# A change to a kernel

A Trainium2 kernel in raw Bass. Each change is traced through the code before it is run; then its result is given, and at the end why.

## The kernel

This version passes the check below. Parts that the changes do not touch are left out, as marked.

~~~python
import concourse.bass as bass
from concourse import mybir
from contextlib import ExitStack
import math
def xattn_moe_kernel(nc, x, ctx, mask, w_q, b_q, w_k, b_k, w_v, b_v, w_o, b_o,
                     w_p, sim, temp, w1, b1, w2, b2, out):
    f32, bf16, i32, u32 = mybir.dt.float32, mybir.dt.bfloat16, mybir.dt.int32, mybir.dt.uint32
    ALU, ACT, AX = mybir.AluOpType, mybir.ActivationFunctionType, mybir.AxisListType
    NB, S, D = x.shape
    SK = ctx.shape[1]
    NE, _, F = w1.shape
    H = 16
# ... lines 13 to 15 left out
    NTOK = NB * S
    NP = NB // 2
    TOPK = 2
# ... lines 19 to 28 left out
    PART = NB * 3 // 4
    N_TILES = (NTOK * TOPK + NE * (P - 1)) // P
    FULL_TILES = -(-(PART * S * TOPK - NE * (P - 1)) // P)
    PART_DONE = (PART * S * TOPK + NE * (P - 1)) // P
    PART_TILES = [FULL_TILES, N_TILES - FULL_TILES]
    ROW = 132
    SKIP = 1 << 20
    RING = 2
    FRING = 8
    N_CONSTS = 16
    N_ZEROS = 3
    AHEAD = 3
    DRAINED = 20
# ... lines 42 to 47 stand in the diff
    assert (NE - 1) * FC < 32
    lists = nc.dram_tensor("lists", (NE * REGION, ROW), f32, kind="Internal").ap()
    results = nc.dram_tensor("results", (TOPK * NTOK, D), f32, kind="Internal").ap()
    est = ExitStack()
    with est:
        def sb(name, shape, dt=f32):
            return est.enter_context(nc.sbuf_tensor(name, shape, dt))
        def sem(name):
            return est.enter_context(nc.semaphore(name))
        identf = sb("identf", [P, P])
        identb = sb("identb", [P, P], bf16)
# ... lines 59 to 66 left out
        dests = sb("dests", [P, NB, TOPK], i32)
# ... lines 68 to 122 left out
        x2 = sb("x2", [P, NB, D])
        rows = sb("rows", [P, RING, 2, TOPK, ROW])
# ... lines 125 to 130 left out
        diff = sb("diff", [P, NB])
        ohs = sb("ohs", [P, 2, TOPK, NE])
# ... lines 133 to 135 left out
        prod = sb("prod", [P, 2 * TOPK, NE])
        slots = sb("slots", [P, RING, 2 * TOPK], i32)
# ... lines 138 to 158 left out
        didx = sb("didx", [P, FRING], i32)
# ... lines 160 to 163 left out
        expd = sb("expd", [P, NB])
        den = sb("den", [P, NB])
        p1 = sb("p1", [P, NB])
        p2 = sb("p2", [P, NB])
        xt = sb("xt", [P, FRING, ROW])
        w1c = sb("w1c", [P, 2, F])
        xtT = sb("xtT", [P, 2, P])
        h = sb("h", [P, 2, F])
        hT = sb("hT", [P, 2, F])
        eo = sb("eo", [P, FRING, D])
        CH = 4
# ... lines 175 to 181 stand in the diff
        ps_t = est.enter_context(nc.psum_tensor("ps_t", [P, 2, 512], f32))
        ps_x = est.enter_context(nc.psum_tensor("ps_x", [P, 512], f32))
        ps_o = est.enter_context(nc.psum_tensor("ps_o", [P, 512], f32))
        tabs = [[bank[:, 512 - (n + 1) * PTT:512 - n * PTT] for n in range(3)] for bank in (ps_s[:, 0, :], ps_o)]
        assert HG * SK <= 512 - 3 * PTT
        l_w, l_sim, l_bqk, l_mask, l_rows, l_ffn = (
            sem(n) for n in ("l_w", "l_sim", "l_bqk", "l_mask", "l_rows", "l_ffn"))
        consts, filled, prefilled = sem("consts"), sem("filled"), sem("prefilled")
        wt_done, wt_copied, wpt_copied, simt_copied = (sem(n) for n in ("wt_done", "wt_copied", "wpt_copied", "simt_copied"))
        sim_sqd, sim_inv, sim_dir, simt_done, wgp_done, wgp_copied = (
            sem(n) for n in ("sim_sqd", "sim_inv", "sim_dir", "simt_done", "wgp_done", "wgp_copied"))
        mask_step, mask_ready, bvo_done, bo_ready = sem("mask_step"), sem("mask_ready"), sem("bvo_done"), sem("bo_ready")
        zeroed, itemp, headmask4_ready, bqs_ready = (sem(n) for n in ("zeroed", "itemp", "headmask4_ready", "bqs_ready"))
        x_loaded = [sem(f"x_loaded{r}") for r in range(RING)]
        c_loaded = [sem(f"c_loaded{r}") for r in range(RING)]
        scattered = [sem(f"scattered{r}") for r in range(RING)]
        names = ("bn1 ln1 bn2 ln2 var1 var2 n2_ready rs1 rs2 rn_ready xn_ready xb_ready xT_done xT_ready q_done q_ready cT_done cT_ready k_done k_ready "
                 "kbd_ready v_done v_ready s_done maxA max23 subA sub2 expA exp2 exp3 t0_done t1_done t2_done t3_done "
                 "t0_ready t1_ready t2_ready t3_ready sums_ready rec_ready recx_ready recT_done recT_ready av_done cx_ready "
                 "o_done x2_ready xn2_ready dest_ready xn2T_done xn2T_ready g_done sq_ready dots_ready "
                 "gv_ready top_ready idx_ready diff_ready ohs_ready sel_ready selmid_ready selsum_ready "
                 "rank_done rk_ready prod_ready slot_ready").split()
        E = {n: sem(n) for n in names}
# ... lines 205 to 222 stand in the diff
            assert known(b) or b.min_val >= 0
            if known(b):
                b = min(b, n - 1)
            if not known(b) or b >= 0:
                eng.wait_ge(s, b + 1)
        def after_b(eng, s, b):
            after(eng, s, b, NB)
        def after_tile(eng, s, j):
            after(eng, s, j, N_TILES)
        def settled(eng):
            eng.nop(nofuse=True)
        def after_dma(eng, ring, b, r, n=16):
            assert known(b) or b.min_val >= r
            if not known(b) or b >= 0:
                eng.wait_ge(ring[r], (b - r) * (n // len(ring)) + n)
        def steps(eng, step, first, last, lo, hi, body=RING, between=None):
            n = (hi - lo + 1) // body * body
            for i in range(first, lo + 1):
                if between is not None:
                    between(i)
                if i < lo:
                    step(i, i)
            with eng.Fori(lo, lo + n - body + 1, body) as i0:
                for u in range(body):
                    step(i0 + u, lo + u)
            for i in range(lo + n, last + 1):
                step(i, i)
        def has(i, k, n=NP):
            return not known(i) or 0 <= i + k < n
# ... lines 252 to 255 left out
        def _(sp):
            def step(J, m):
                r = m % RING
                if has(J, 0):
                    after(sp, E["xn_ready"], J - RING)
                    after(sp, E["xb_ready"], J - RING)
                    sp.dma_start(xin[:, r, :, :], (x[2 * J:2 * J + 2, :, :] if known(J) else x[bass.ds(J * 2, 2), :, :]
                                                   ).rearrange("a s d -> s a d")).then_inc(x_loaded[r], 16)
                    after(sp, E["cT_done"], J - RING)
                    sp.dma_start(cin[0:SK, r, :, :], (ctx[2 * J:2 * J + 2, :, :] if known(J) else ctx[bass.ds(J * 2, 2), :, :]
                                                      ).rearrange("a s d -> s a d")).then_inc(c_loaded[r], 16)
            step(0, 0)
            sp.dma_start(wnat[:, 1, :], w_k).then_inc(l_w, 16)
            sp.dma_start(wnat[:, 0, :], w_q).then_inc(l_w, 16)
            sp.dma_start(simn[:, :], sim).then_inc(l_sim, 16)
            sp.dma_start(b1n[:, :], b1.rearrange("e (c f) -> (e c) f", f=P)).then_inc(l_sim, 16)
            sp.dma_start(maski[:, :], mask.rearrange("a b q k -> (a b q) k")).then_inc(l_mask, 16)
            step(1, 1)
            sp.dma_start(w1s[:, :].rearrange("p (e f) -> p e f", e=NE), w1.rearrange("e d f -> d e f")).then_inc(l_ffn, 16)
            sp.dma_start(w2s[:, :].rearrange("p (e c d) -> p e c d", e=NE, c=FC),
                          w2.rearrange("e (c p) d -> p e c d", p=P)).then_inc(l_ffn, 16)
            sp.dma_start(b2s[:, :], b2.rearrange("e d -> (e d)").partition_broadcast(P)).then_inc(l_ffn, 16)
            steps(sp, step, RING, NP - 1, RING, NP - 1)
            sp.wait_ge(filled, 1)
            for e in range(NE):
                sp.dma_start(lists[e * REGION:e * REGION + P, :], fill[:, :]).then_inc(prefilled, 16)
            def rows_are_there(part, batches):
                for r in range(RING):
                    sp.wait_ge(scattered[r], batches // (2 * RING) * 16 * 2 * TOPK)
                sp.wait_ge(rows_ready, part + 1)
            sp.wait_ge(prefilled, 16 * NE)
# ... lines 287 to 294 stand in the diff
            early = PART_TILES[0] // FRING * FRING
            steps(sp, load_tile, 0, early - 1, FRING, early - 1, FRING)
            rows_are_there(1, NB)
            res = results.rearrange("(k c t p) d -> c k p t d", k=TOPK, t=CH, p=P)
            def all_returned(tiles):
                for r in range(FRING):
# ... lines 301 to 307 stand in the diff
            for j in range(late, max(N_TILES, late + PART // CH)):
                if j < N_TILES:
                    load_tile(j, j)
                if j < late + PART // CH:
                    load_results(j - late)
# ... lines 313 to 323 stand in the diff
            nc.gpsimd.memset(identf[:, :], 0.0).then_inc(consts, 1)
            nc.gpsimd.memset(onesb[:, :], 1.0).then_inc(consts, 1)
            nc.gpsimd.memset(headmask[:, :], 1.0).then_inc(consts, 1)
            nc.gpsimd.memset(neghalf[:, :], -0.5).then_inc(consts, 1)
            nc.gpsimd.memset(fill[:, :], 0.0).then_inc(consts, 1)
            nc.gpsimd.memset(selsum[:, 0, 0, :], 0.0).then_inc(consts, 1)
            pool.wait_ge(consts, 6)
            nc.gpsimd.affine_select(out=identf[:, :], in_=identf[:, :], compare_op=ALU.not_equal, fill=1.0, base=0,
                                    pattern=[[-1, P]], channel_multiplier=1).then_inc(consts, 1)
            nc.gpsimd.affine_select(out=headmask[:, :], in_=headmask[:, :], compare_op=ALU.is_ge, fill=0.0, base=0,
                                    pattern=[[-DH, H]], channel_multiplier=1).then_inc(consts, 1)
# ... lines 335 to 342 left out
            nc.gpsimd.iota(starts[:, 2, :, :], [[0, 2], [F, NE]], base=0, channel_multiplier=0,
                           allow_small_or_imprecise_dtypes=True).then_inc(consts, 1)
            nc.gpsimd.iota(list_base[:, :, :], [[0, 2], [REGION, NE]], base=P, channel_multiplier=0,
                           allow_small_or_imprecise_dtypes=True).then_inc(consts, 1)
            nc.gpsimd.iota(iota_p[:, :], [[1, 1]], base=0, channel_multiplier=1,
                           allow_small_or_imprecise_dtypes=True).then_inc(consts, 1)
            nc.gpsimd.iota(dests[:, :, :], [[P, NB], [NTOK, TOPK]], base=0, channel_multiplier=1).then_inc(consts, 1)
            nc.gpsimd.iota(fill[:, D:D + 1].bitcast(i32), [[1, 1]], base=SKIP, channel_multiplier=0).then_inc(filled, 1)
            pool.wait_ge(consts, N_CONSTS)
            pool.dma_start(bo_row[:, :], b_o.partition_broadcast(P)).then_inc(l_rows, 16)
# ... lines 353 to 365 stand in the diff
                r = m % RING
                after_dma(pool, scattered, J - RING, r, 16 * 2 * TOPK)
                settled(pool)
                nc.gpsimd.tensor_copy(rows[:, r, :, :, D:D + 1].rearrange("p s k o -> p (s k o)").bitcast(i32), pair(dests, J)
                                      ).then_inc(E["dest_ready"], 1)
            def similarity():
                pool.wait_ge(sim_sqd, 1)
                nc.gpsimd.tensor_scalar(sim_n2[:, 1:2], sim_n2[:, 0:1], NORM_EPS2, 1.0, ALU.max, ALU.mult).then_inc(sim_inv, 1)
                pool.wait_ge(sim_inv, 1)
                nc.gpsimd.tensor_tensor(sim_n2[:, 2:3], sim_n2[:, 1:2], neghalf[0:NE, :], ALU.pow).then_inc(sim_inv, 1)
                pool.wait_ge(sim_inv, 2)
                pool.wait_ge(itemp, 1)
                nc.gpsimd.tensor_tensor(sim_n2[:, 3:4], sim_n2[:, 2:3], invtemp[0:NE, :], ALU.mult).then_inc(sim_inv, 1)
            def first_power(J, m):
# ... lines 380 to 383 left out
                nc.gpsimd.tensor_scalar(ve1[:, :], mv1[:, r, :, 1], LN_EPS, 1.0, ALU.add, ALU.mult).then_inc(E["var1"], 1)
# ... lines 385 to 387 left out
            def second_power(J, m):
# ... lines 389 to 392 left out
                nc.gpsimd.tensor_scalar(ve2[:, :], mv2[:, r, :, 1], LN_EPS, 1.0, ALU.add, ALU.mult).then_inc(E["var2"], 1)
# ... lines 394 to 396 left out
            def gate_power(J, m):
# ... lines 398 to 401 left out
                nc.gpsimd.tensor_scalar(n2c[:, :], n2[:, r, :], NORM_EPS2, 1.0, ALU.max, ALU.mult).then_inc(E["n2_ready"], 1)
# ... lines 403 to 405 left out
            def first_norm(J, m):
# ... lines 407 to 410 left out
                for s in range(2):
                    last = nc.gpsimd.tensor_scalar(xn[:, s, :], xin[:, r, s, :], mv1[:, r, s, 0:1], rstd1[:, r, s:s + 1],
                                                   ALU.subtract, ALU.mult)
                last.then_inc(E["xn_ready"], 1)
            def residual_start(J, m):
                r = m % 2
                after_dma(pool, x_loaded, J, r)
                nc.gpsimd.tensor_tensor(pair(x2, J).rearrange("p (a n) -> p a n", a=2), xin[:, r, :, :],
                                        bo[:, :].unsqueeze(1).to_broadcast([P, 2, D]), ALU.add).then_inc(E["xb_ready"], 1)
            def keys_by_head(J, m):
                after(pool, E["k_ready"], J)
                after_b(pool, E["s_done"], J * 2 - 3)
                nc.gpsimd.tensor_tensor(kbd[:, m % 2, :, :, :], kT[:, :, :].unsqueeze(2).to_broadcast([P, 2, HG, SK]),
                                        headmask4[:, :].unsqueeze(1).unsqueeze(3).to_broadcast([P, 2, HG, SK]), ALU.mult
                                        ).then_inc(E["kbd_ready"], 1)
            def step(J, m):
# ... lines 427 to 439 left out
                if has(J, -2, NP - 2):
                    scatter(J - 2, m - 2, 1)
                if has(J, -1, NP - 1):
                    gate_power(J - 1, m - 1)
                if has(J, -2, NP - 2):
                    scatter(J - 2, m - 2, 0)
                if has(J, -1, NP - 2):
                    destinations(J - 1, m - 1)
                if has(J, 0):
                    second_power(J, m)
# ... lines 450 to 461 stand in the diff
                nc.gpsimd.indirect_dma_start(results, bass.IndirectOffsetOnAxis(ap=didx[:, r:r + 1], axis=0),
                                             eo[:, r, :], None, bounds_check=TOPK * NTOK - 1, oob_is_err=False
                                             ).then_inc(returned[r], 16)
# ... lines 465 to 484 stand in the diff
                for b in mine:
                    nc.gpsimd.tensor_tensor(x2[:, b, :], ys[:, c, 0, b % CH, :], x2[:, b, :], ALU.add).then_inc(pool_sum1, 1)
                for b in mine:
                    pool.wait_ge(pool_sum1, summed_before(b + 1, True))
                    nc.gpsimd.tensor_tensor(x2[:, b, :], ys[:, c, 1, b % CH, :], x2[:, b, :], ALU.add).then_inc(pool_sum2, 1)
        @block.tensor
        def _(pe):
            pe.wait_ge(l_w, 16 * 5)
            pe.wait_ge(consts, N_CONSTS)
            for n in range(4):
# ... lines 495 to 513 left out
            def scores(J, m, s):
# ... lines 515 to 518 left out
                for g in range(G):
                    rws = slice(g * QR, (g + 1) * QR)
# ... lines 521 to 578 left out
            def turn_context(J, m):
                r = m % 2
                after_dma(pe, c_loaded, J, r)
# ... lines 582 to 607 left out
            def step(J, m):
# ... lines 609 to 621 left out
                if known(J - 1) and J - 1 == PART // 2 + 3:
                    after_b(pe, E["subA"], 2 * (J - 1) - 1)
                    count_rows(PART // 2 - 1, ps_s[:, 0, 512 - NE:512])
# ... lines 625 to 651 left out
                if known(J - 2) and J - 2 == NP - 1:
                    after_b(pe, E["subA"], NB - 1)
# ... lines 654 to 746 left out
            steps(pe, step, 1, 17, 6, 14)
# ... lines 748 to 750 left out
            def tile(j, m):
                if has(j, 2, N_TILES):
                    r, q = m % 2, (m + 2) % FRING
                    after_dma(pe, xt_loaded, j + 2, q)
                    after_tile(pe, FE["xtT_ready"], j)
                    nc.tensor.transpose(ps_u[r][:, 0:P], xt[:, q, 0:D], identf[:, :]).then_inc(FE["xtT_done"], 1)
                if has(j, 1, N_TILES):
                    r = (m + 1) % 2
                    after_tile(pe, FE["xtT_ready"], j + 1)
                    after_tile(pe, FE["w1c_ready"], j + 1)
                    after_tile(pe, FE["h_ready"], j - 1)
# ... lines 762 to 764 left out
                    last.then_inc(FE["up_done"], 1)
                if has(j, -1, N_TILES):
# ... lines 767 to 770 left out
                    after_tile(pe, FE["act_ready"], j - 1)
                    after_tile(pe, FE["eo_ready"], b - 2)
# ... lines 773 to 775 left out
                    last.then_inc(FE["down_done"], 1)
            def between(j):
# ... lines 778 to 787 left out
                elif j == DRAINED - 1:
                    after(pe, E["rk_ready"], NP - 1)
                    count_rows(NP - 1, ps_x[:, 0:NE])
                elif j == DRAINED + 8:
                    after(pe, E["xn2T_ready"], NP - 1)
                    tables(1)
                elif j == DRAINED + 11:
                    pe.wait_ge(tab_ready, 5)
            steps(pe, tile, -2, N_TILES, DRAINED + 11, N_TILES - 3, FRING, between)
        @block.scalar
        def _(act):
# ... lines 799 to 804 left out
            nc.scalar.activation(warm[:, :], neghalf[:, :], ACT.Exp)
# ... lines 806 to 831 left out
            def exp_first(J, s):
                p = pr[:, s, 0:HA, :].rearrange("p h k -> p (h k)")
                after_b(act, E["subA"], J * 2 + s)
                nc.scalar.activation(p, p, ACT.Exp).then_inc(E["expA"], 1)
            def exp_second(J, s):
                p = pr[:, s, HA:HB, :].rearrange("p h k -> p (h k)")
                after_b(act, E["sub2"], J * 2 + s)
                nc.scalar.activation(p, p, ACT.Exp).then_inc(E["exp2"], 1)
            def exp_last(J, m, s):
# ... lines 841 to 846 left out
                for hd in range(HB, H):
                    last = nc.scalar.activation(pr[:, s, hd, :], ps_s[:, 3, (hd - HB) * SK:(hd - HB + 1) * SK], ACT.Exp,
# ... lines 849 to 928 left out
                if has(J, -2, NP - 1):
                    turned(J - 2)
                if has(J, -1):
                    probs_out(J - 1, 1, 2)
                if has(J, -1):
                    sums_out(J - 1)
            act.wait_ge(zeroed, N_ZEROS)
            act.wait_ge(bqs_ready, 1)
            step(-1, -1)
            act.wait_ge(wt_done, 2)
# ... lines 939 to 944 stand in the diff
                r = m % 2
                if has(j, 2, N_TILES):
                    b = j + 2
                    e = act.value_load(tab_w[0:1, b:b + 1] if known(b) else tab_w[0:1, bass.ds(b, 1)],
                                       min_val=0, max_val=(NE - 1) * F)
                    after_tile(act, FE["up_done"], j)
                    settled(act)
                    nc.scalar.activation(w1c[:, r, :], w1s[:, bass.ds(e, F)], ACT.Copy).then_inc(FE["w1c_ready"], 1)
                if has(j, 0, N_TILES):
                    after_tile(act, FE["h_ready"], j)
                    after_tile(act, FE["down_done"], j - 2)
                    nc.scalar.activation(hT[:, r, :], h[:, r, :], ACT.Gelu).then_inc(FE["act_ready"], 1)
            def between(j):
                if j == 4:
                    turned(NP - 1)
                elif j == 8:
                    gated(NP - 1, NP - 1)
                elif j == DRAINED + 11:
# ... lines 963 to 977 stand in the diff
            nc.vector.memset(ones16[:, :], 1.0).then_inc(zeroed, 1)
            nc.vector.memset(rows[:, :, :, :, :], 0.0).then_inc(zeroed, 1)
            dve.wait_ge(zeroed, N_ZEROS)
            dve.wait_ge(consts, N_CONSTS)
            nc.vector.tensor_reduce(headmask4[:, :], headmask[:, :].rearrange("p (g j) -> p j g", g=G), AX.X, ALU.add
                                    ).then_inc(headmask4_ready, 1)
            dve.wait_ge(l_bqk, 16 * 3)
            nc.vector.tensor_scalar(bqs[:, :], bq[:, :], SCALE, None, ALU.mult).then_inc(bqs_ready, 1)
            def bank(n, nb=1):
                return ps_s[:, n:n + nb, 0:HG * SK].rearrange("p n (h k) -> p n h k", k=SK)
# ... lines 988 to 994 left out
            def less_maximum(J, s, n):
# ... lines 996 to 1000 left out
                hd = slice(n * HG, (n + nb) * HG)
                nc.vector.tensor_tensor(pr[:, s, hd, :].rearrange("p (n h) k -> p n h k", h=HG), bank(n, nb),
                                        grouped(mx[:, s, hd]).unsqueeze(3).to_broadcast([P, nb, HG, SK]),
                                        ALU.add).then_inc(E["subA" if n == 0 else "sub2"], 1)
            def sum_most(J, m, s):
                after_b(dve, E["exp2"], J * 2 + s)
                nc.vector.tensor_reduce(sums[:, m % 2, s, 0:HB], pr[:, s, 0:HB, :], AX.X, ALU.add).then_inc(E["sums_ready"], 1)
            def reciprocals(J, m):
                after_b(dve, E["sums_ready"], J * 2 + 1)
                after_b(dve, E["exp3"], J * 2 + 1)
                nc.vector.reciprocal(rec[:, :], sums[:, m % 2, :, :].rearrange("p s h -> p (s h)")).then_inc(E["rec_ready"], 1)
# ... lines 1012 to 1016 left out
            def context(J):
# ... lines 1018 to 1020 left out
                nc.vector.tensor_tensor(cxT[:, :], ps_o[:, 0:256], recT[:, :], ALU.mult).then_inc(E["cx_ready"], 1)
            def residual(J):
                after(dve, E["o_done"], J)
                after(dve, E["xb_ready"], J)
                nc.vector.tensor_tensor(pair(x2, J), ps_o[:, 256:512], pair(x2, J), ALU.add).then_inc(E["x2_ready"], 1)
            def at(ap, b):
                return ap[:, b, :] if known(b) else ap[:, bass.ds(b, 1), :].rearrange("p a n -> p (a n)")
            def second_stats(J):
# ... lines 1029 to 1031 left out
                for s in range(2):
                    last = nc.vector.bn_stats(st2[:, s, :], at(x2, J * 2 + s))
# ... lines 1034 to 1041 left out
            def first_stats(J, m):
                after_dma(dve, x_loaded, J, m % RING)
# ... lines 1044 to 1055 left out
            def second_norm(J, m):
# ... lines 1057 to 1059 left out
                after_dma(dve, scattered, J - RING, m % RING, 16 * 2 * TOPK)
                for s in range(2):
                    last = nc.vector.tensor_scalar(rows[:, m % RING, s, :, 0:D], at(x2, J * 2 + s).unsqueeze(1).to_broadcast([P, TOPK, D]),
                                                   mv2[:, r, s, 0:1], rstd2[:, r, s:s + 1], ALU.subtract, ALU.mult)
                last.then_inc(E["xn2_ready"], 1)
            def gates(J, m):
# ... lines 1066 to 1068 left out
                for s in range(2):
                    last = nc.vector.tensor_scalar(gv[:, s, :], dots[:, s, :], rn[:, r, s:s + 1], MASKED, ALU.mult, ALU.max)
# ... lines 1071 to 1077 left out
            def best_places(J):
# ... lines 1079 to 1083 left out
                dcol = diff[:, 2 * J:2 * J + 2] if known(J) else diff[:, bass.ds(J * 2, 2)]
                nc.vector.tensor_tensor(dcol, top8[:, :, 1], top8[:, :, 0], ALU.subtract).then_inc(E["diff_ready"], 1)
            def one_hots(J):
                after(dve, E["idx_ready"], J)
                nc.vector.tensor_tensor(ohs[:, :, :, :], iota_e[:, 0:NE].unsqueeze(1).unsqueeze(1).to_broadcast([P, 2, TOPK, NE]),
                                        idx8[:, :, 0:TOPK].unsqueeze(3).to_broadcast([P, 2, TOPK, NE]), ALU.is_equal
                                        ).then_inc(E["ohs_ready"], 1)
            def chosen(J):
                after(dve, E["ohs_ready"], J)
                after(dve, E["rank_done"], J - 1)
                nc.vector.tensor_tensor(sel[:, :, :], ohs[:, :, 0, :], ohs[:, :, 1, :], ALU.add).then_inc(E["sel_ready"], 1)
            def chosen_sum(J, m):
# ... lines 1096 to 1098 left out
                nc.vector.tensor_tensor(selsum[:, r, 1, :], selsum[:, r, 0, :], sel[:, 0, :], ALU.add).then_inc(E["selmid_ready"], 1)
            def chosen_sums(J, m):
                r = m % 2
                after(dve, E["selmid_ready"], J)
                nc.vector.tensor_tensor(selsum[:, 1 - r, 0, :], selsum[:, r, 1, :], sel[:, 1, :], ALU.add).then_inc(E["selsum_ready"], 1)
            def ranks(J):
                after(dve, E["rank_done"], J)
                nc.vector.tensor_tensor(rk[:, :, :], ps_x[:, 0:2 * NE].rearrange("p (s e) -> p s e", s=2), list_base[:, :, :], ALU.add
                                        ).then_inc(E["rk_ready"], 1)
            def rows_of_lists(J):
                after(dve, E["rk_ready"], J)
                nc.vector.tensor_tensor(prod[:, :, :].rearrange("p (s k) e -> p s k e", s=2), ohs[:, :, :, :],
                                        rk[:, :, :].unsqueeze(2).to_broadcast([P, 2, TOPK, NE]), ALU.mult).then_inc(E["prod_ready"], 1)
            def rows_taken(J, m):
                after(dve, E["prod_ready"], J)
                with nc.allow_low_precision(reason="rows are whole numbers below 2**24, summed in float32"):
                    nc.vector.tensor_reduce(slots[:, m % RING, :], prod[:, :, :], AX.X, ALU.add).then_inc(E["slot_ready"], 1)
# ... lines 1116 to 1120 left out
            def tables(part, stage):
                if stage == 0:
# ... lines 1123 to 1132 left out
                if part == 0 and stage == 0:
                    written(nc.vector.tensor_copy(tiles_i[:, 0, 0, :], cnt0[:, :]),
                            nc.vector.tensor_scalar(tiles_i[:, 0, 1, :], cnt0[:, :], float(P - 1), None, ALU.add),
                            nc.vector.scalar_tensor_tensor(starts[:, 1, 0, :], cnt0[:, :], -float(P), list_base[:, 0, :],
                                                           ALU.add, ALU.add))
                elif part == 0 and stage == 1:
                    written(nc.vector.tensor_scalar(tiles_i[:, 1, :, :], tiles_i[:, 0, :, :], P.bit_length() - 1, None,
                                                    ALU.arith_shift_right))
                elif part == 0 and stage == 2:
                    written(nc.vector.tensor_copy(tiles0[:, :, :], tiles_i[:, 1, :, :]))
                elif part == 0 and stage == 3:
                    written(nc.vector.tensor_tensor_scan(cum[:, 0:W], ones16[:, 0:W], now, 0.0, ALU.mult, ALU.add))
                elif part == 1 and stage == 0:
                    written(nc.vector.tensor_copy(cnt[:, :], ps_x[:, 0:NE]))
                elif part == 1 and stage == 1:
                    written(nc.vector.tensor_scalar(tiles_i[:, 0, 0, :], cnt[:, :], float(P - 1), None, ALU.add),
                            nc.vector.scalar_tensor_tensor(starts[:, 1, :, :], cnt[:, :].unsqueeze(1).to_broadcast([P, 2, NE]),
                                                           -float(P), list_base[:, :, :], ALU.add, ALU.add))
                elif part == 1 and stage == 2:
                    written(nc.vector.tensor_scalar(tiles_i[:, 1, 0, :], tiles_i[:, 0, 0, :], P.bit_length() - 1, None,
                                                    ALU.arith_shift_right))
                elif part == 1 and stage == 3:
                    written(nc.vector.tensor_copy(tiles1[:, :], tiles_i[:, 1, 0, :]))
                elif part == 1 and stage == 4:
# ... lines 1157 to 1159 left out
                elif part == 1 and stage == 5:
                    written(nc.vector.tensor_tensor_scan(cum[:, :], ones16[:, :], todo[:, :], 0.0, ALU.mult, ALU.add),
                            nc.vector.tensor_tensor(upto[:, :], done[:, :], todo[:, :], ALU.add))
                elif stage == HEADS[part]:
                    written(nc.vector.tensor_tensor(ahead[:, 0:W], now, cum[:, 0:W], ALU.subtract),
                            nc.vector.tensor_scalar(cmp[:, 0:W], cum[:, 0:W], iota_p[:, 0:1], None, ALU.is_le))
                elif stage == HEADS[part] + 1:
                    written(nc.vector.scalar_tensor_tensor(twice(starts[:, 0, :, :]), ahead[:, 0:W], float(P),
                                                           twice(list_base[:, :, :]), ALU.mult, ALU.add),
                            nc.vector.tensor_reduce(which[:, :], cmp[:, 0:W], AX.X, ALU.add))
                    if part == 0:
                        written(nc.vector.tensor_scalar(upto[:, 0:NE], ahead[:, 0:NE], float(FULL_TILES), 0.0, ALU.add, ALU.max))
                elif stage == HEADS[part] + 2:
# ... lines 1173 to 1175 left out
                elif stage == HEADS[part] + 3:
                    written(nc.vector.tensor_tensor(start_oh[:, :, 0:W], starts[:, :, :, :].rearrange("p n a e -> p n (a e)")[:, :, 0:W],
                                                    oh_t[:, 0:W].unsqueeze(1).to_broadcast([P, 3, W]), ALU.mult))
                elif stage == HEADS[part] + 4:
                    written(nc.vector.tensor_reduce(start[:, :], start_oh[:, :, 0:W], AX.X, ALU.add))
                elif stage == HEADS[part] + 5:
                    written(nc.vector.scalar_tensor_tensor(first[:, :], iota_p[:, :], float(P), start[:, 0:1], ALU.mult, ALU.add))
                elif stage == HEADS[part] + 6:
                    nc.vector.tensor_copy(cols[:, 0:1], start[:, 2:3]).then_inc(cols_ready, 1)
                    nc.vector.tensor_tensor(cols[:, 1:2], first[:, :], start[:, 1:2], ALU.min).then_inc(cols_ready, 1)
                elif stage == HEADS[part] + 7:
# ... lines 1187 to 1189 left out
            def table_rows(part):
# ... lines 1191 to 1193 left out
                nc.vector.tensor_scalar(bias_at[:, a:z], tabs[part][0][0:1, 0:z - a], float(FC) / F, None, ALU.mult
# ... lines 1195 to 1197 left out
                nc.vector.tensor_scalar(skip[:, a:z], tabs[part][2][:, 0:z - a], iota_p[:, 0:1], float(SKIP), ALU.is_gt, ALU.mult
# ... lines 1199 to 1203 left out
                nc.vector.scalar_tensor_tensor(tab_b[:, a:z], bias_at[:, a - AHEAD:z - AHEAD], 32.0, bias_at[:, a:z],
                                               ALU.mult, ALU.add).then_inc(tab_ready, 1)
# ... lines 1206 to 1208 left out
            def step(J, m):
# ... lines 1210 to 1241 left out
                if known(J - 0) and J - 0 == PART // 2 + 3:
# ... lines 1243 to 1245 left out
                if known(J) and J == PART // 2 + 3 + 0:
# ... lines 1247 to 1249 left out
                if known(J) and J == PART // 2 + 3 + 0:
# ... lines 1251 to 1253 left out
                if known(J) and J == PART // 2 + 3 + 0:
# ... lines 1255 to 1257 left out
                if known(J) and J == PART // 2 + 3 + 0:
# ... lines 1259 to 1261 left out
                if known(J) and J == PART // 2 + 3 + 0:
# ... lines 1263 to 1265 left out
                if known(J) and J == PART // 2 + 3 + 0:
# ... lines 1267 to 1269 left out
                if known(J) and J == PART // 2 + 3 + 0:
# ... lines 1271 to 1273 left out
                if known(J) and J == PART // 2 + 3 + 0:
# ... lines 1275 to 1277 left out
                if known(J) and J == PART // 2 + 3 + 0:
# ... lines 1279 to 1283 left out
                if known(J) and J == PART // 2 + 3 + 0:
# ... lines 1285 to 1287 left out
                if known(J) and J == PART // 2 + 3 + 0:
# ... lines 1289 to 1291 left out
                if known(J) and J == PART // 2 + 3 + 0:
# ... lines 1293 to 1297 left out
            nc.vector.tensor_scalar(negb[:, :, :], maski[:, :].unsqueeze(1).to_broadcast([P, HG, SK]), 0.0, MASKED,
                                    ALU.is_equal, ALU.mult).then_inc(mask_ready, 1)
# ... lines 1300 to 1303 left out
            nc.vector.reciprocal(anyk[:, 1:2], anyk[:, 0:1]).then_inc(mask_step, 1)
            dve.wait_ge(mask_step, 3)
            nc.vector.tensor_scalar(anyk[:, 2:3], anyk[:, 1:2], 0.0, None, ALU.mult).then_inc(mask_step, 1)
            step(-1, -1)
            dve.wait_ge(mask_step, 4)
            dve.wait_ge(l_rows, 16 * 2)
            nc.vector.reciprocal(invtemp[:, :], tempc[:, :]).then_inc(itemp, 1)
            dve.wait_ge(bvo_done, 1)
            nc.vector.scalar_tensor_tensor(bo[:, :], bo_row[:, :], anyk[:, 2:3], ps_t[:, 0, 0:D], ALU.add, ALU.add).then_inc(bo_ready, 1)
            steps(dve, step, 0, 17, 6, 13)
            dve.wait_ge(tab_ready, 3)
# ... lines 1315 to 1320 stand in the diff
                    both = dve.value_load(tab_b[0:1, t:t + 1] if known(t) else tab_b[0:1, bass.ds(t, 1)],
                                          min_val=0, max_val=33 * (NE - 1) * FC)
                    e1, e2 = both % 32, both // 32 * (D // FC)
                if has(j, -1, N_TILES):
                    q = (m - 1) % FRING
                    after_dma(dve, returned, j - 1 - FRING, q)
                    after_tile(dve, FE["down_done"], j - 1)
                    nc.vector.tensor_tensor(eo[:, q, :], ps_s[:, 2 + (m - 1) % 2, 0:D], b2s[:, bass.ds(e2, D)], ALU.add
                                            ).then_inc(FE["eo_ready"], 1)
                if has(j, 3, N_TILES):
                    r = (m + 1) % 2
# ... lines 1332 to 1337 stand in the diff
                    after_tile(dve, FE["up_done"], j + 2)
                    nc.vector.tensor_tensor(h[:, r, :].rearrange("p (c t) -> p c t", c=FC),
                                            ps_s[:, r, :].rearrange("p (c t) -> p c t", c=FC),
                                            b1T[:, bass.ds(e1, FC)].unsqueeze(2).to_broadcast([P, FC, P]), ALU.add
                                            ).then_inc(FE["h_ready"], 1)
            def between(j):
                if j == 0:
                    second_norm(NP - 1, NP - 1)
                    gates(NP - 2, NP - 2)
                    best(NP - 2)
                elif j == 1:
                    best_places(NP - 2)
                    one_hots(NP - 2)
                elif j == 2:
# ... lines 1352 to 1357 stand in the diff
                    rows_of_lists(NP - 2)
                    rows_taken(NP - 2, NP - 2)
                elif j == 12:
                    gates(NP - 1, NP - 1)
                    best(NP - 1)
                elif j == 13:
                    best_places(NP - 1)
                    one_hots(NP - 1)
                elif j == 14:
                    chosen(NP - 1)
                    chosen_sum(NP - 1, NP - 1)
                    chosen_sums(NP - 1, NP - 1)
                elif j == 17:
                    ranks(NP - 1)
                elif j == 18:
                    rows_of_lists(NP - 1)
                    rows_taken(NP - 1, NP - 1)
                elif DRAINED <= j < DRAINED + 7:
                    for stage in range((j - DRAINED) * 2, (j - DRAINED) * 2 + 2):
                        tables(1, stage)
                elif j == DRAINED + 8:
                    table_rows(1)
# ... lines 1380 to 1403 stand in the diff
_OUTS = [((32, 128, 128), 'float32')]
def kernel(**inputs):
    import numpy as _np
    import concourse.bacc as _bacc
    from concourse import mybir as _mybir
    from concourse.bass_utils import run_bass_kernel_spmd as _run
    nc = _bacc.Bacc("TRN2", target_bir_lowering=False, num_devices=1)
    arrays, args = {}, []
    for name in _INS:
        a = _np.ascontiguousarray(inputs[name])
# ... lines 1414 to 1422 left out
~~~

## The check

Each version is built for the chip and then run in the instruction-level simulator with its race detector on. The run must end, and the outputs must be finite and agree with the reference within bounds. A version can fail by a data race, a semaphore race, a deadlock, NaN or inf, wrong values, a read of memory that it has not written, or a refusal by the build. The simulator fills memory that was never written with NaN and refuses most reads of bytes that still belong to an earlier tile. The race detector takes semaphore waits and drains, with what follows from them, as order. Queue order serves between TensorE's matmuls and transposes, except in the row-tile case below; on another engine it does not order a compute instruction's write after an earlier compute instruction's read, whatever the distance. It also counts as data races, when nothing orders them, two engines on one PSUM bank and 32-partition quadrant, reads included; two matmuls from different row tiles of one tiling mode into one bank and quadrant; and two Pool instructions in which different Q7 cores both read or both write the same 16 partitions, the cores being counted from each operand's start partition. A wait on an engine's compute instruction covers its earlier compute instructions. Most reads of SBUF or PSUM bytes last written under another tensor's name are refused, padding included.

## Change 1, to the kernel above

~~~diff
--- before.py
+++ after.py
@@ -42,6 +42,8 @@
     HEADS = (4, 6)
     TAB_STAGES = [n + 8 for n in HEADS]
     PTT = 64
+    EARLY = 8
+    POOL_OF_8 = (2, 5, 7)
     assert NB % 4 == 0 and PART % 4 == 0 and max(PART_TILES) + AHEAD <= PTT
     assert HG * SK <= 512 and HG == 4
     TT = N_TILES + AHEAD
@@ -175,7 +177,7 @@
         ys = sb("ys", [P, NB // CH, TOPK, CH, D])
         warm = sb("warm", [P, 1])
         def on_pool(b):
-            return b % 8 in (2, 5, 7)
+            return b >= EARLY and b % 8 in POOL_OF_8
         def summed_before(b, pool):
             return sum(on_pool(n) == pool for n in range(b))
         ps_s = est.enter_context(nc.psum_tensor("ps_s", [P, 4, 512], f32))
@@ -205,18 +207,21 @@
         cnt_done, cnt_copied, tab_step, cols_ready, rows_ready, again_ready, again_T, skip_ready, tab_ready, p_step, bias_step = (
             sem(n) for n in ("cnt_done", "cnt_copied", "tab_step", "cols_ready", "rows_ready", "again_ready", "again_T", "skip_ready",
                              "tab_ready", "p_step", "bias_step"))
+        exp_ready, all_given = sem("exp_ready"), sem("all_given")
         xt_loaded = [sem(f"xt_loaded{r}") for r in range(FRING)]
         returned = [sem(f"returned{r}") for r in range(FRING)]
         fnames = "xtT_done xtT_ready didx_ready w1c_ready up_done h_ready act_ready down_done eo_ready".split()
         FE = {n: sem(n) for n in fnames}
-        y_loaded = [sem("y_loaded_part0")] + [sem(f"y_loaded{c}") for c in range(PART // CH, NB // CH)]
+        y_loaded = [sem(f"y_loaded{c}") for c in range(NB // CH)]
         sum1, sum2, weighted, pool_sum1, pool_sum2, stored = (
             sem(n) for n in ("sum1", "sum2", "weighted", "pool_sum1", "pool_sum2", "stored"))
         def after_y(eng, c):
-            if c < PART // CH:
-                eng.wait_ge(y_loaded[0], 16 * TOPK * (PART // CH))
-            else:
-                eng.wait_ge(y_loaded[c - PART // CH + 1], 16 * TOPK)
+            eng.wait_ge(y_loaded[c], 16 * TOPK)
+        def store(eng, c):
+            eng.wait_ge(sum2, summed_before(CH * (c + 1), False))
+            eng.wait_ge(pool_sum2, summed_before(CH * (c + 1), True))
+            eng.dma_start(out[c * CH:(c + 1) * CH, :, :].rearrange("t p d -> p t d"), x2[:, c * CH:(c + 1) * CH, :]
+                          ).then_inc(stored, 16)
         def known(b):
             return isinstance(b, int)
         def after(eng, s, b, n=NP):
@@ -287,8 +292,8 @@
             rows_are_there(0, PART)
             def load_tile(j, m):
                 r = m % FRING
-                after(sp, FE["xtT_done"], j - FRING)
-                after_dma(sp, returned, j - FRING, r)
+                after_tile(sp, FE["xtT_done"], j - FRING)
+                after_tile(sp, FE["didx_ready"], j - FRING)
                 row = sp.value_load(tab_r[0:1, j:j + 1] if known(j) else tab_r[0:1, bass.ds(j, 1)],
                                     min_val=0, max_val=NE * REGION - P)
                 sp.dma_start(xt[:, r, :], lists[bass.ds(row, P), :]).then_inc(xt_loaded[r], 16)
@@ -301,7 +306,7 @@
                     sp.wait_ge(returned[r], len(range(r, tiles, FRING)) * 16)
             def load_results(c):
                 for k in range(TOPK):
-                    sp.dma_start(ys[:, c, k, :, :], res[c, k]).then_inc(y_loaded[max(0, c - PART // CH + 1)], 16)
+                    sp.dma_start(ys[:, c, k, :, :], res[c, k]).then_inc(y_loaded[c], 16)
             late = PART_DONE + FRING + 1
             steps(sp, load_tile, early, late - 1, early, late - 1, FRING)
             all_returned(PART_DONE)
@@ -313,11 +318,8 @@
             all_returned(N_TILES)
             for c in range(PART // CH, NB // CH):
                 load_results(c)
-            for c in range(NB // CH):
-                sp.wait_ge(sum2, summed_before(CH * (c + 1), False))
-                sp.wait_ge(pool_sum2, summed_before(CH * (c + 1), True))
-                sp.dma_start(out[c * CH:(c + 1) * CH, :, :].rearrange("t p d -> p t d"), x2[:, c * CH:(c + 1) * CH, :]
-                             ).then_inc(stored, 16)
+            for c in range(PART // CH, NB // CH):
+                store(sp, c)
             sp.wait_ge(stored, 16 * (NB // CH))
         @block.gpsimd
         def _(pool):
@@ -353,13 +355,13 @@
             pool.dma_start(tempc[:, :], temp.partition_broadcast(P)).then_inc(l_rows, 16)
             pool.wait_ge(zeroed, N_ZEROS)
             pool.wait_ge(headmask4_ready, 1)
-            def scatter(J, m, s):
+            def scatter(J, m, s, ks=range(TOPK)):
                 r = m % RING
                 after(pool, E["dest_ready"], J)
                 after(pool, E["xn2_ready"], J)
                 after(pool, E["slot_ready"], J)
                 settled(pool)
-                for k in range(TOPK):
+                for k in ks:
                     nc.gpsimd.indirect_dma_start(lists, bass.IndirectOffsetOnAxis(ap=slots[:, r, s * TOPK + k:s * TOPK + k + 1], axis=0),
                                                  rows[:, r, s, k, :], None).then_inc(scattered[r], 16)
             def destinations(J, m):
@@ -450,12 +452,16 @@
             step(-2, -2)
             step(-1, -1)
             steps(pool, step, 0, 15, 4, 13)
-            def give_back(j, m):
+            def places(j, m):
                 r = m % FRING
                 after_dma(pool, xt_loaded, j, r)
                 after_dma(pool, returned, j - FRING, r)
                 nc.gpsimd.tensor_tensor(didx[:, r:r + 1], xt[:, r, D:D + 1].bitcast(i32), skip[:, j:j + 1] if known(j) else
                                         skip[:, bass.ds(j, 1)], ALU.add).then_inc(FE["didx_ready"], 1)
+            def give_back(j, m):
+                r = m % FRING
+                if has(j, 1, N_TILES):
+                    places(j + 1, m + 1)
                 after_tile(pool, FE["didx_ready"], j)
                 after_tile(pool, FE["eo_ready"], j)
                 settled(pool)
@@ -465,20 +471,18 @@
             def between(j):
                 if j == 9:
                     gate_power(NP - 1, NP - 1)
-                elif j == 10:
-                    scatter(NP - 2, NP - 2, 0)
-                elif j == 13:
-                    scatter(NP - 2, NP - 2, 1)
-                elif j == 21:
-                    scatter(NP - 1, NP - 1, 0)
-                elif j == 24:
-                    scatter(NP - 1, NP - 1, 1)
+                elif 10 <= j < 14:
+                    scatter(NP - 2, NP - 2, (j - 10) // TOPK, [(j - 10) % TOPK])
+                elif 21 <= j < 25:
+                    scatter(NP - 1, NP - 1, (j - 21) // TOPK, [(j - 21) % TOPK])
                 elif j == DRAINED + 11:
                     pool.wait_ge(skip_ready, 2)
             destinations(NP - 2, NP - 2)
             destinations(NP - 1, NP - 1)
             pool.wait_ge(skip_ready, 1)
-            steps(pool, give_back, 0, N_TILES - 1, DRAINED + 11, N_TILES - 1, FRING, between)
+            places(0, 0)
+            steps(pool, give_back, 0, N_TILES - 1, DRAINED + 11, N_TILES - 2, FRING, between)
+            nc.gpsimd.memset(warm[:, :], 0.0).then_inc(all_given, 1)
             for c in range(NB // CH):
                 mine = [b for b in range(c * CH, (c + 1) * CH) if on_pool(b)]
                 pool.wait_ge(weighted, TOPK * summed_before(CH * (c + 1), True))
@@ -939,6 +943,8 @@
             nc.scalar.activation(wg[:, 0:D], ps_t[:, 1, 0:P], ACT.Copy).then_inc(wpt_copied, 1)
             nc.scalar.activation(b1T[:, 0:NE * FC], ps_t[:, 1, P:P + NE * FC], ACT.Copy).then_inc(wpt_copied, 1)
             steps(act, step, 0, 17, 5, 14)
+            act.wait_ge(E["diff_ready"], PART // 2)
+            nc.scalar.activation(expd[:, 0:PART], diff[:, 0:PART], ACT.Exp).then_inc(exp_ready, 1)
             act.wait_ge(l_ffn, 16 * 3)
             act.wait_ge(tab_ready, 3)
             def tile(j, m):
@@ -963,15 +969,22 @@
                     act.wait_ge(tab_ready, 5)
             steps(act, tile, -2, N_TILES - 1, DRAINED + 11, N_TILES - 3, FRING, between)
             act.wait_ge(E["diff_ready"], NP)
-            nc.scalar.activation(expd[:, :], diff[:, :], ACT.Exp).then_inc(p_step, 1)
-            act.wait_ge(p_step, 5)
-            for c in range(NB // CH):
+            nc.scalar.activation(expd[:, PART:NB], diff[:, PART:NB], ACT.Exp).then_inc(exp_ready, 1)
+            def weigh(c):
                 after_y(act, c)
                 for b in range(c * CH, (c + 1) * CH):
                     if on_pool(b):
                         for k, p in enumerate((p1, p2)):
                             y = ys[:, c, k, b % CH, :]
                             nc.scalar.activation(y, y, ACT.Copy, scale=p[:, b:b + 1]).then_inc(weighted, 1)
+            act.wait_ge(p_step, 3)
+            for c in range(PART // CH):
+                weigh(c)
+            for c in range(PART // CH):
+                store(act, c)
+            act.wait_ge(p_step, 6)
+            for c in range(PART // CH, NB // CH):
+                weigh(c)
         @block.vector
         def _(dve):
             nc.vector.memset(vpad[:, :, :, :], 0.0).then_inc(zeroed, 1)
@@ -1315,6 +1328,24 @@
             dve.wait_ge(wpt_copied, 2)
             dve.wait_ge(l_ffn, 16 * 3)
             ps_u = [ps_t[:, 0, :], ps_t[:, 1, :]]
+            def chances(part, stage):
+                s = slice(0, PART) if part == 0 else slice(PART, NB)
+                if stage == 0:
+                    dve.wait_ge(exp_ready, part + 1)
+                    nc.vector.tensor_scalar(den[:, s], expd[:, s], 1.0, None, ALU.add).then_inc(p_step, 1)
+                elif stage == 1:
+                    dve.wait_ge(p_step, 3 * part + 1)
+                    nc.vector.reciprocal(p1[:, s], den[:, s]).then_inc(p_step, 1)
+                else:
+                    dve.wait_ge(p_step, 3 * part + 2)
+                    nc.vector.tensor_tensor(p2[:, s], expd[:, s], p1[:, s], ALU.mult).then_inc(p_step, 1)
+            def first_sum(b):
+                nc.vector.scalar_tensor_tensor(x2[:, b, :], ys[:, b // CH, 0, b % CH, :], p1[:, b:b + 1], x2[:, b, :],
+                                               ALU.mult, ALU.add).then_inc(sum1, 1)
+            def second_sum(b):
+                dve.wait_ge(sum1, summed_before(b + 1, False))
+                nc.vector.scalar_tensor_tensor(x2[:, b, :], ys[:, b // CH, 1, b % CH, :], p2[:, b:b + 1], x2[:, b, :],
+                                               ALU.mult, ALU.add).then_inc(sum2, 1)
             def tile(j, m):
                 t = j - 1 + AHEAD
                 if has(j, -1, N_TILES) or has(t, 0, N_TILES):
@@ -1332,6 +1363,15 @@
                     after_tile(dve, FE["up_done"], j + 1)
                     after_tile(dve, FE["xtT_done"], j + 3)
                     nc.vector.tensor_copy(xtT[:, r, :], ps_u[r][:, 0:P]).then_inc(FE["xtT_ready"], 1)
+                if known(j) and N_TILES - EARLY <= j < N_TILES:
+                    b = j - (N_TILES - EARLY)
+                    if b == 0:
+                        dve.wait_ge(p_step, 3)
+                    if b % CH == 0:
+                        after_y(dve, b // CH)
+                    first_sum(b)
+                    if b > 0:
+                        second_sum(b - 1)
                 if has(j, 2, N_TILES):
                     r = m % 2
                     after_tile(dve, FE["act_ready"], j)
@@ -1352,6 +1392,8 @@
                     chosen(NP - 2)
                     chosen_sum(NP - 2, NP - 2)
                     chosen_sums(NP - 2, NP - 2)
+                elif 7 <= j < 10:
+                    chances(0, j - 7)
                 elif j == 5:
                     ranks(NP - 2)
                 elif j == 6:
@@ -1380,24 +1422,17 @@
                 elif j == DRAINED + 11:
                     dve.wait_ge(tab_ready, 5)
             steps(dve, tile, -3, N_TILES, DRAINED + 11, N_TILES - 4, FRING, between)
-            nc.vector.memset(den[:, :], 1.0).then_inc(p_step, 1)
-            dve.wait_ge(p_step, 2)
-            nc.vector.tensor_tensor(den[:, :], den[:, :], expd[:, :], ALU.add).then_inc(p_step, 1)
-            dve.wait_ge(p_step, 3)
-            nc.vector.reciprocal(p1[:, :], den[:, :]).then_inc(p_step, 1)
-            dve.wait_ge(p_step, 4)
-            nc.vector.tensor_tensor(p2[:, :], expd[:, :], p1[:, :], ALU.mult).then_inc(p_step, 1)
-            dve.wait_ge(p_step, 5)
-            for c in range(NB // CH):
+            for stage in range(3):
+                chances(1, stage)
+            dve.wait_ge(all_given, 1)
+            second_sum(EARLY - 1)
+            for c in range(EARLY // CH, NB // CH):
                 mine = [b for b in range(c * CH, (c + 1) * CH) if not on_pool(b)]
                 after_y(dve, c)
                 for b in mine:
-                    nc.vector.scalar_tensor_tensor(x2[:, b, :], ys[:, c, 0, b % CH, :], p1[:, b:b + 1], x2[:, b, :],
-                                                   ALU.mult, ALU.add).then_inc(sum1, 1)
+                    first_sum(b)
                 for b in mine:
-                    dve.wait_ge(sum1, summed_before(b + 1, False))
-                    nc.vector.scalar_tensor_tensor(x2[:, b, :], ys[:, c, 1, b % CH, :], p2[:, b:b + 1], x2[:, b, :],
-                                                   ALU.mult, ALU.add).then_inc(sum2, 1)
+                    second_sum(b)
 _INS = ['x', 'ctx_1024', 'mask_1x1xSxS2_ik0', 'L0_xattn_W_q', 'L0_xattn_b_q', 'L0_xattn_W_k', 'L0_xattn_b_k',
         'L0_xattn_W_v', 'L0_xattn_b_v', 'L0_xattn_W_o', 'L0_xattn_b_o', 'L0_ffn_Wp', 'L0_ffn_sim_matrix',
         'L0_ffn_temperature', 'L0_ffn_W1', 'L0_ffn_b1', 'L0_ffn_W2', 'L0_ffn_b2']
~~~

### Trace

1. Hunks in order.
- Constants `EARLY = 8` and `POOL_OF_8`. `on_pool` is now false for b < 8.
- New semaphores `exp_ready` and `all_given`. `y_loaded` becomes one semaphore per chunk, with a simpler `after_y` and a shared `store`.
- `load_tile` swaps its `returned` wait for `didx_ready`, and both of its waits now go through `after_tile`.
- `load_results` increments `y_loaded[c]`. SP stores only chunks 6 and 7.
- `scatter` gains `ks`. `places` is split from `give_back` and runs one tile ahead, and the Pool loop bounds change. The scatters are spread over j = 10..13 and 21..24. Pool gains a memset of `warm`.
- ACT computes `expd` in two column ranges, weighs in two parts and stores chunks 0..5.
- DVE gets `chances`, `first_sum` and `second_sum`. Eight batches are summed inside the tile loop, and the tail is rewritten.

2. Sizes. The output shape gives NB = 32 and S = 128 = P, so NP = 16 and PART = 24. NE is not printed as a number. With NE = 8, N_TILES = (8192 + 1016)//128 = 71, FULL_TILES = 41 and PART_DONE = 55, so early = 40 and late = 64. These values fit the assertions shown; NE = 8 is a working value.

3. Does SP overwrite `xt` too early? The readers of slot r are the PE transpose (`xtT_done`) and the Pool add over `xt[:, r, D:D + 1]` (`didx_ready`). `load_tile(8)` waits for both at tile 0, and a middle trip, j = 40, waits for tile 32. The old `after` clamped a known b to 15, whereas `after_tile` clamps to 70, so the trips j ≥ 64 wait for 56 and up. Both readers are covered.

4. Is `xt_loaded[r]` or `returned[r]` now ambiguous? Load j+8 is issued after both waiters on load j have passed, so each `xt_loaded` value has one source. For `returned`, `places(j)` waits for tile j−8's full 16 before `give_back(j)` issues the next DMA of that slot. A value of 16k therefore means k complete DMAs. The Trainium skill, on DMA semaphores, warns about two in-flight DMAs on one semaphore; this wait excludes that.

5. Pool's look-ahead. `places(0, 0)` runs first, then `give_back(j)` runs `places(j+1)`. Slot (j+1)%8 of `didx` was last read by indirect DMA j−7, and `after_dma(pool, returned, j - FRING, r)` with its shifted j closes that. Pool has already issued tile j−7, so no cycle forms.

Loop: lo = 31, hi = 69, n = 39//8*8 = 32, so it covers 31..62 and the known trips 63..70 follow. At j = 70, `has(j, 1, N_TILES)` is false. At j = 31+u, m+1 gives a slot congruent with j+1, and the smallest `returned` index is 24, above any r.

6. Does `places(31)` read `skip` before the second table? It now runs in `give_back(30)`, ahead of `between(31)` and its `skip_ready, 2`. The column range of `table_rows` (lines 1191 to 1193) is left out. However, the printed PART_TILES = [41, 30], and SP reads `tab_r` up to column 39 before part 1's rows, which puts column 31 in part 0. `skip_ready, 1` covers that part. `places(32)` comes after the wait for 2.

7. Scatters. j = 10..13 gives (s, k) = (0,0), (0,1), (1,0), (1,1), and 21..24 repeats that. All four DMAs of each pair are still issued, so the 64 increments per pair hold. DVE raises `slot_ready` for pairs 14 and 15 at j = 6 and j = 18, which Pool at 10 and 21 can await without a cycle.

8. `expd` and `chances`. ACT waits for `diff_ready` ≥ 12, meaning columns 0..23, which are exactly those it reads. Is that met before DVE needs `exp_ready`? `best_places(NP-2)` is at j = 1 of the tile loop, so pairs 0..13 lie earlier, and DVE's first `exp_ready` wait is at j = 7. The branch `7 <= j < 10` shadows no printed branch.

Part 0 takes `p_step` 1..3, and part 1 waits for 4 and 5 and ends at 6. All six increments come from DVE in order. ACT's waits for 3 and 6 fall after `p2` of each part. Columns 24..31 of `expd`, `den`, `p1` and `p2` are written before use. The operands are fp32 SBUF with immediates or [P,1] scalars.

9. DVE sums inside the loop. lo = 31 and hi = 67 give n = 37//8*8 = 32, so 31..62 is dynamic and 63..71 is known. The branch `known(j) and N_TILES - EARLY <= j` is thus met at every j from 63 to 70, b = 0..7. With another NE the count would need recomputing, but 71 agrees with the chosen EARLY = 8.

At j = 63, b = 0 waits `p_step` 3 and `y_loaded[0]` ≥ 32. At j = 67, b = 4 waits `y_loaded[1]`. `second_sum(b-1)` waits `sum1` ≥ b, after b+1 first sums have been issued. After the loop, `second_sum(7)` waits for 8.

10. Can DVE at j = 63 hang? `load_results(0)` needs `all_returned(55)`, so tiles 0..54, and DVE wrote `eo` 54 at j = 55. SP then needs `load_tile(64)`, which waits for `xtT_done` and `didx_ready` of 56. PE transposes 56 at trip 54, and Pool does `places(56)` in `give_back(55)`, which needs `eo` 55, written at DVE j = 56. For j = 67, `load_tile(65)` needs tile 57, also past. In-trip, the `xtT` copy of tile 66 needs load 66, which SP issues after chunks 0 and 1 without waiting on DVE's sums. No cycle.

11. Write after read on `x2`. DVE read `x2[:, b, :]` in `bn_stats` and `second_norm`, and queue order does not count for the new write. The wait `p_step` ≥ 3 is on DVE's own later instructions, so it covers those reads. Pool's sums of b = 10..23 follow `weighted`, which follows ACT's `p_step` 3. Pairs up to 11 were normalised before that. Pairs 12..15 follow `p_step` 6.

12. `ys` and the chunk semaphores. Each `y_loaded[c]` gets two DMAs, 32 in all, and is awaited only at 32, so partial counts do not matter. ACT scales only `on_pool` batches while DVE reads the others.

13. Stores and tail. For c = 0 and 1, `pool_sum2` and `weighted` waits are ≥ 0, which pass at once. Before b = 24, Pool owns 10, 13, 15, 18, 21 and 23, six batches; DVE owns 18. ACT finishes `weigh(0..5)` before its first store, so Pool is never starved of `weighted`. DVE waits for nothing after ACT's stores except what ACT has already raised. ACT then does `weigh(6)` and `weigh(7)`, and SP's two stores follow. `stored` ≥ 128 needs all eight DMAs, whichever queue issued them.

14. `warm` memset. ACT wrote `warm` at the start. Pool's write follows `eo_ready`, from `down_done`, from `act_ready`, which covers ACT's earlier instructions. `all_given` has one increment, and Pool reaches it without waiting on anything after DVE's `chances(1, ...)`: `eo_ready` 70 comes at DVE j = 71, inside the loop.

15. Weighing. No fault remains. The riskiest new access is DVE's in-loop write of `x2` with `ys` and `p1`; `dve.wait_ge(p_step, 3)` with `after_y(dve, b // CH)` closes it. The left-out column range in `table_rows` is a small residue. The forecast is a pass.

Verdict before the run: it passes the check (chance of passing: 88 in 100).

### Result

The version passed the check. It also gave the right result on a Trainium2 chip.

## Why change 1 passed

A near version failed with a data race:

~~~text
RaceCondition: Single-core race (core 0)
WRITE(x2) without proper synchronization with prior op READ(x2) that updates stored to 32, but this WRITE only waited on stored >= 0. The prior op is SDMA packets on HWDGE queue of Activation (qActDynamicHW) engines 0,1,2,3,4,5,6,7,8,9,10,11,12,13,14,15 (#7 on engine 0).
Prior Instruction I-7672 : ACT DMACopy wait:S[pool_sum2]>=0 out=[dt.float32@out_0_dram_set+65536:[[128, 128], [16384, 4], [1, 128]]] in=[dt.float32@x2_set+512:[[4096, 128], [128, 4], [1, 128]]] queue=qActDynamicHW mode=Copy oob_is_err=True cce_op=AluOpType.bypass single_packet=False ant_dge_precooked=True  update:S[stored]+=16
[cut]
~~~

From that version to this one:

~~~diff
--- before.py
+++ after.py
@@ -1364,5 +1364,5 @@
                     after_tile(dve, FE["xtT_done"], j + 3)
                     nc.vector.tensor_copy(xtT[:, r, :], ps_u[r][:, 0:P]).then_inc(FE["xtT_ready"], 1)
-                if known(j) and j >= N_TILES - EARLY:
+                if known(j) and N_TILES - EARLY <= j < N_TILES:
                     b = j - (N_TILES - EARLY)
                     if b == 0:
~~~

The easiest place to break is the hand-over from the DVE loop to its tail. `steps(dve, tile, -3, N_TILES, ...)` has a last trip at j = N_TILES, one beyond the eight trips meant for b = 0..7. `N_TILES - EARLY <= j < N_TILES` excludes it. Eight `first_sum` and seven `second_sum` are therefore issued in the loop, and the tail's `second_sum(EARLY - 1)` is the eighth. `store(act, 1)` waits for `summed_before(8, False)` = 8, so the eighth `sum2` is the last write to batches 0..7 and the store follows every one of them.

The near version lacked the upper bound. At j = N_TILES it had b = 8, so it issued `first_sum(8)` and `second_sum(7)`. That `second_sum(7)` raised `sum2` to 8 and released the store. The message's prior op is an ACT copy whose source `x2_set+512` is batch 4 onward, four batches, with `pool_sum2`>=0: chunk 1. The write is not named. It is likely the tail's repeated `second_sum(7)`, which waits for nothing on `stored`.

The rule comes from the message: a compute write needs a wait that covers the earlier DMA read on an HWDGE queue. The repeats would also have added batch 7's second term and batch 8's first term twice (not run).

The trace in hindsight. The forecast was right. Step 9 decided it: the branch met for b = 0..7 only, with `second_sum(7)` left to the tail. It quoted only the lower bound, however, and neither it nor step 13 tied the missing upper bound to the store's `sum2` count. Step 15 ranked the `p_step` wait above it.

Step 10 is false at "`places(56)` in `give_back(55)`, which needs `eo` 55, written at DVE j = 56": `places` stands before the `eo_ready` wait, so only `eo` 54, from DVE j = 55, is needed through `give_back(54)`. Its conclusion stands.

NE = 8 in step 2 was a working value. Steps 6 and 8 rested partly on left-out lines; the pass settles both for this simulated run.

To carry over. When work moves from a tail into the known last trips of a software-pipelined loop, check both ends of the trip condition against the loop's extra trip, and check that the count which releases the store is reached only by the last write to its data.
